# A change to a kernel

A Trainium2 kernel in raw Bass. Each change is traced through the code before it is run; then its result is given, and at the end why.

## The inputs

From the reference program:

~~~python
kernel_name = 'mk_flamingo_gated_d4_seqx_r8_5355d6'
~~~

The reference program's inputs, by name, type and shape:

~~~text
x: float32 [2, 256, 512]
ctx_4096: float32 [2, 512, 512]
g_xattn: float32 [4]
g_ffn: float32 [4]
L0_xattn_Wq: float32 [512, 4096]
L0_xattn_Wk: float32 [512, 512]
L0_xattn_Wv: float32 [512, 512]
L0_xattn_Wo: float32 [4096, 512]
L0_ffn_W_org: float32 [512, 512]
L0_ffn_lora_down: float32 [8, 512, 64]
L0_ffn_lora_up: float32 [8, 64, 512]
L0_ffn_lora_keys: float32 [8, 128]
L0_ffn_Wq: float32 [128, 512]
L1_xattn_Wq: float32 [1536, 512]
L1_xattn_Wk: float32 [384, 512]
L1_xattn_Wv: float32 [384, 512]
L1_xattn_Wo: float32 [512, 1536]
L1_ffn_route_w: float32 [8, 512]
L1_ffn_A: float32 [8, 16, 512]
L1_ffn_Bw: float32 [8, 512, 16]
L2_xattn_Wq: float32 [512, 512]
L2_xattn_Wk: float32 [512, 128]
L2_xattn_Wv: float32 [512, 128]
L2_xattn_Wo: float32 [512, 512]
L2_ffn_gate_w: float32 [1376, 512]
L2_ffn_up_w: float32 [1376, 512]
L2_ffn_down_w: float32 [512, 1376]
L2_ffn_gate_a: float32 [16, 512]
L2_ffn_gate_b: float32 [1376, 16]
L2_ffn_up_a: float32 [16, 512]
L2_ffn_up_b: float32 [1376, 16]
L2_ffn_down_a: float32 [16, 1376]
L2_ffn_down_b: float32 [512, 16]
L3_xattn_x1_scale: float32 [1]
L3_xattn_x1_zp: float32 [1]
L3_xattn_x2_scale: float32 [1]
L3_xattn_x2_zp: float32 [1]
L3_ffn_w_gate: float32 [1376, 512]
L3_ffn_w_up: float32 [1376, 512]
L3_ffn_w_down: float32 [512, 1376]
~~~

## The kernel

This version passes the check below. Parts that the changes do not touch are left out, as marked.

~~~python
from contextlib import ExitStack
import concourse.bass as bass
from concourse import mybir
ALU = mybir.AluOpType
ACT = mybir.ActivationFunctionType
AX = mybir.AxisListType
F32 = mybir.dt.float32
# ... lines 8 to 14 stand in the diff
KT = D // P
B = 2
ROWS = 512
RT = ROWS // P
CTX = 512
S = CTX + ROWS // B
VT = S // P
HI, LO = 0, 1
PAIRS = ((HI, HI), (HI, LO), (LO, HI))
FH = 1376
FT = -(-FH // P)
FPAD = FT * P
QCH = 3 * FT
MXB = 32
NQ = D // MXB
RNE = 1.5 * 2.0 ** 23
# ... lines 31 to 33 left out
class Count:
    def __init__(self, sem):
        self.sem, self.n, self.it, self.per = sem, 0, None, 0
    def enter(self, it, per):
        self.it, self.per, self.base, self.n = it, per, self.n, 0
    def leave(self, trips):
        assert self.n == self.per, (self.sem, self.n, self.per)
        self.n, self.it = self.base + trips * self.per, None
    def at(self, n):
        return n if self.it is None else self.it * self.per + (self.base + n)
    def inc(self, instruction):
        instruction.then_inc(self.sem, 1)
        self.n += 1
        return self.n
    def wait(self, engine, n=None):
        engine.wait_ge(self.sem, self.at(self.n if n is None else n))
class Attention:
    def __init__(self, tag, heads, kv, hd, tiles, first_tile, before):
        self.tag, self.heads, self.kv, self.hd = tag, heads, kv, hd
        self.g = heads // kv
        self.items = RT * heads
        self.pairs = self.items // 2
        self.scale = float(hd) ** -0.5
        inner, last = {}, {}
# ... lines 58 to 80 left out
        self.place = {j: i + 1 for i, j in enumerate(order)}
        assert len(self.place) == len(order) == 3 * kv + 3 * kv + heads + RT * heads
        self.bank = {j: 7 for j in order}
# ... lines 84 to 87 left out
        self.bank[self.tail[0]], self.bank[self.tail[1]] = 3, 6
# ... lines 89 to 112 left out
        self.before = before.after if before else dict.fromkeys(count, 0)
        self.after = {n: self.before[n] + count[n] for n in count}
A0 = Attention("l0", 32, 4, 128, (2, 5, 8, 11, 18, 21, 24, 27), 0, None)
A1 = Attention("l1", 16, 4, 96, (2, 5, 10), 8, A0)
def build(nc, t, out):
    with ExitStack() as ctx:
        sems = {}
        def sem(name):
            if name not in sems:
                sems[name] = ctx.enter_context(nc.semaphore(name))
            return sems[name]
        def sb(name, shape, dt=F32, scope=ctx):
            return scope.enter_context(nc.sbuf_tensor(name, shape, dt))
        ps = ctx.enter_context(nc.psum_tensor("ps", [P, 8, 512], F32))
        w3gu = nc.dram_tensor("w3gu", (2, FPAD, D), BF16, kind="Internal").ap()
        w3d = nc.dram_tensor("w3d", (D, FPAD), BF16, kind="Internal").ap()
        def bank(b, n=512, p=P):
            return ps[0:p, b, 0:n]
        ident = sb("ident", [P, P])
        x = sb("x", [P, RT, D])
        xT = sb("xT", [P, 2, KT, ROWS], F32R)
# ... lines 134 to 136 left out
        mv = sb("mv", [P, RT, 2])
        vare = sb("vare", [P, RT])
        rstd = sb("rstd", [P, RT])
        neghalf = sb("neghalf", [P, RT])
        one = sb("one", [P, 1])
        dve_seq = Count(sem("dve_seq"))
        rows_and_turned = sb("rows_and_turned", [P, 2, RT * D])
        xn = rows_and_turned[:, 0].rearrange("p (r n) -> p r n", r=RT)
        xTf = rows_and_turned[:, 1].rearrange("p (k n) -> p k n", k=KT)
        early = ExitStack()
        ctxT = sb("ctxT", [P, 2, KT, B * CTX], F32R, early)
        with ExitStack() as grp:
# ... lines 149 to 158 left out
            with ExitStack() as g2:
                vv0 = sb("vv0", [P, 2, B * VT, 2 * A0.hd], F32R, g2)
                worg = sb("worg", [P, KT, D], F32, g2)
                fwq = sb("fwq", [P, KT, P], F32, g2)
                w3a = sb("w3a", [P, 3 * D], F32, g2)
                fkeys = sb("fkeys", [P, 8], F32, g2)
# ... lines 165 to 177 left out
            w3scale = spare[:, 6 * D + 6 * NQ:6 * D + 6 * NQ + 3 * NQ // 2].bitcast(BF16)
# ... lines 179 to 192 stand in the diff
            coef = sb("coef", [B, 8], F32, grp)
# ... lines 194 to 200 stand in the diff
            wb = sb("wb", [P, D], F32, grp)
            top = sb("top", [P, RT, 1], F32, grp)
# ... lines 203 to 228 left out
        wdT = sb("wdT", [P, FT, D], BF16)
        identb = sb("identb", [P, P], BF16)
        amax = sb("amax", [P, 3, 64])
        minv = sb("minv", [P, 64])
        gate16 = sb("gate16", [P, 1])
# ... lines 234 to 246 stand in the diff
            fh = sb("fh", [P, D], F32, grp)
            f2gb3 = sb("f2gb3", [96, FT, 2, P], F32R, grp)
# ... lines 249 to 251 left out
            f2daT = sb("f2daT", [16, ROWS], F32, grp)
            zeros = sb("zeros", [P, D], F32R, grp)
# ... lines 254 to 260 stand in the diff
            h8 = sb("h8", [P, FPAD], F8, grp)
# ... lines 262 to 269 stand in the diff
            v.sem_inc(sem("layer_done"), 1)
        def add_to_x(r, b, gate, counter):
            nc.vector.scalar_tensor_tensor(x[:, r, :], bank(b), tg[:, gate:gate + 1], x[:, r, :],
                                           ALU.mult, ALU.add).then_inc(counter, 1)
# ... lines 274 to 281 left out
            nc.vector.tensor_scalar(vare[:], mv[:, :, 1], 1e-5, None, ALU.add).then_inc(sem("ln_var"), 1)
            v.wait_ge(sem("ln_rstd"), 1)
            for r in range(RT):
                nc.vector.tensor_scalar(xn[:, r, :], x[:, r, :], mv[:, r, 0:1], rstd[:, r:r + 1],
                                        ALU.subtract, ALU.mult).then_inc(sem("rows_ready"), 1)
        def ln_row(s, r):
            return 1 + RT * (s - 1) + r + 1
# ... lines 289 to 296 left out
            nc.vector.tensor_scalar(vare[:, r:r + 1], mv[:, r, 1:2], 1e-5, None, ALU.add).then_inc(sem("ln_var"), 1)
        def ln_row_out(v, s, r):
            v.wait_ge(sem("ln_rstd"), ln_row(s, r))
            nc.vector.tensor_scalar(xn[:, r, :], x[:, r, :], mv[:, r, 0:1], rstd[:, r:r + 1],
                                    ALU.subtract, ALU.mult).then_inc(sem("rows_ready"), 1)
# ... lines 302 to 308 left out
            g.wait_ge(sem("ln_var"), 1)
            g.wait_ge(sem("const"), 4)
            nc.gpsimd.tensor_tensor(rstd[:], vare[:], neghalf[:], ALU.pow).then_inc(sem("ln_rstd"), 1)
        def ln_pool(g, s):
            for r in range(RT):
                g.wait_ge(sem("ln_var"), ln_row(s, r))
                nc.gpsimd.tensor_tensor(rstd[:, r:r + 1], vare[:, r:r + 1], neghalf[:, r:r + 1],
                                        ALU.pow).then_inc(sem("ln_rstd"), 1)
# ... lines 317 to 321 left out
            pe.wait_ge(sem("rows_ready"), RT * u + r + 1)
# ... lines 323 to 328 left out
        def turn_between(pe, u, work):
            turn_row(pe, u, 0)
            for r in range(RT):
                if r + 1 < RT:
                    turn_row(pe, u, r + 1)
                pe.wait_ge(sem("xT_hi"), RT * u + r + 1)
                work(r)
        def turn_act(a, u, plain=False, which=range(RT)):
            for r in which:
                a.wait_ge(sem("turned"), RT * u + r + 1)
# ... lines 339 to 351 stand in the diff
        def per_block(ap):
            return ap.unsqueeze(2).to_broadcast([ap.shape[0], ap.shape[1], MXB])
        def att_wait(engine, A, name, n):
            if A.before[name] + n > 0:
                engine.wait_ge(sem(f"att_{name}"), A.before[name] + n)
        def att_sp(sp, A, u, between=None):
            def load_weights(n):
                if n in (0, A0.stored):
                    sp.wait_ge(sem("xT_hi"), RT * u + RT)
# ... lines 361 to 363 left out
            def store_weights(n):
                sp.wait_ge(sem("w3_done"), n * 4 + 4)
                gate_up = w3gu.rearrange("w (f p) n -> p f w n", p=P)
                down = w3d.rearrange("(k p) (f c) -> p f k c", p=P, c=P)
# ... lines 368 to 372 left out
            for j, entry in enumerate(A.stream):
# ... lines 374 to 395 left out
                else:
                    sp.dma_start(to[0:A.hd], t[f"{A.tag}_wo"][h]).then_inc(arrived, 16)
                if j == 2 and between:
                    between()
# ... lines 400 to 405 stand in the diff
                nc.gpsimd.tensor_tensor(w3turn[:], one[:], one[:], ALU.mult)
                nc.gpsimd.tensor_scalar(w3y[:], w3y[:], 6.0, -6.0, ALU.min, ALU.max).then_inc(sem("w3_done"), 1)
                g.wait_ge(sem("w3_done"), n * 4 + 1)
                nc.gpsimd.tensor_tensor(w3y[:], w3y[:], w3a[:], ALU.add).then_inc(sem("w3_done"), 1)
# ... lines 410 to 416 left out
            for j, entry in enumerate(A.stream):
                w, h, part = entry
                n = KT * A.hd
                if w == "k":
                    dst, src = wk[:, :, 0:n], raw[:, j % 2, 0:n]
                    att_wait(g, A, "w_full", A.place["K", h - 1, 1] if h else 0)
# ... lines 423 to 428 stand in the diff
                else:
                    dst, src = wo[0:A.hd, h % 2], raw[0:A.hd, j % 2, :]
                    att_wait(g, A, "w_full", A.place["O", h - 2, RT - 1] if h >= 2 else 0)
# ... lines 432 to 437 left out
                if entry in A.round_after:
                    round_weights(A.round_after[entry])
                if A is A1 and entry == ("o", 6, 0):
# ... lines 441 to 446 stand in the diff
            b, j = divmod(c, 3)
            return values_of[A][:, part, b * VT + 2 * j:b * VT + 2 * j + 2, :]
        def att_pe(pe, A, u):
            hd = A.hd
            vv = values_of[A]
            def wait(name, n):
                att_wait(pe, A, name, n)
# ... lines 454 to 552 left out
            pe.wait_ge(sem("xT_lo"), (u // 2 + 1) * RT)
# ... lines 554 to 582 left out
            def wait(name, n):
                att_wait(a, A, name, n)
# ... lines 585 to 624 left out
        def att_dve(v, A, gate):
            hd = A.hd
            def wait(name, n):
                att_wait(v, A, name, n)
# ... lines 629 to 709 left out
            for r in range(RT):
                what = ("O", A.heads - 1, r)
# ... lines 712 to 726 stand in the diff
                                    pattern=[[1, D]], channel_multiplier=-64).then_inc(sem("f0_member"), 1)
# ... lines 728 to 780 stand in the diff
                                 scale=1.0 / (ROWS // B) * float(P) ** -0.5).then_inc(sem("f0_qc"), 1)
# ... lines 782 to 791 stand in the diff
            v.wait_ge(sem("f0_exp"), 1)
            dve_seq.inc(nc.vector.reciprocal(soft[:, 10:11], soft[:, 9:10]))
            dve_seq.wait(v)
            nc.vector.tensor_scalar(coef[:], soft[:, 0:8], soft[:, 10:11], None, ALU.mult).then_inc(sem("f0_coef"), 1)
            v.wait_ge(sem("f0_small"), 3)
            nc.vector.tensor_copy(coefT[:], bank(2, B, 8)).then_inc(sem("f0_coefT"), 1)
            v.wait_ge(sem("f0_small"), 4)
            nc.vector.tensor_copy(spread[:], bank(3, KT * B).rearrange("p (k b) -> p k b", k=KT)).then_inc(
# ... lines 800 to 809 stand in the diff
                ln_row_dve(v, 2, r, sem("added"), 0 * RT + r + 1)
        def mlp1_sp(sp):
            att_wait(sp, A1, "w_full", A1.place["K", A1.kv - 1, 1])
# ... lines 813 to 864 left out
                add_to_x(r, 4 + r, 3, sem("added"))
                ln_row_dve(v, 4, r, sem("added"), 1 * RT + r + 1)
# ... lines 867 to 878 left out
            g.wait_ge(sem("layer_done"), 3)
# ... lines 880 to 923 left out
                pe.wait_ge(sem("xT_lo"), 2 * RT + r + 1)
# ... lines 925 to 1171 left out
            v.sem_inc(sem("rows_ready"), RT)
# ... lines 1173 to 1175 left out
                add_to_x(r, 4 + r, 4, sem("added"))
                ln_row_dve(v, 5, r, sem("added"), 2 * RT + r + 1)
        SHIFT = 6
        def mx_fp6(v, out, src, q8, slot, parts):
            nb = src.shape[1] // MXB
            peak = amax[:, slot]
            top = 7.5 * 2.0 ** -SHIFT
# ... lines 1183 to 1204 stand in the diff
# ... lines 1205 to 1212 left out
            sp.wait_ge(sem("layer_done"), 5)
# ... lines 1214 to 1245 left out
                f2_split_lo(g, "wd", n)
# ... lines 1247 to 1256 stand in the diff
                f2_split_lo(g, "wg", n)
                f2_split_lo(g, "wd", n)
        col_banks = (7, 4)
        def att3_columns_pe(pe, b):
# ... lines 1261 to 1268 stand in the diff
            pe.wait_ge(sem("xT_lo"), 4 * RT)
# ... lines 1270 to 1336 left out
            a.wait_ge(sem("layer_done"), 5)
            nc.scalar.activation(thrice(f2a[:, HI]), f2a_raw[:].unsqueeze(2).to_broadcast([P, KT, 3, 32]),
                                 ACT.Copy).then_inc(sem("f2_a_hi"), 1)
        def mlp2_loop_act(a):
            a.wait_ge(sem("f2_aT_full"), 1)
            nc.scalar.activation(f2aT[:], bank(7, 512, 96), ACT.Copy).then_inc(sem("f2_aT"), 1)
# ... lines 1343 to 1352 stand in the diff
                if j >= 2:
                    a.wait_ge(sem("f2_down"), j - 1)
                nc.scalar.activation(f2h[:, j % 2, HI], fh[:], ACT.Copy).then_inc(sem("f2_hi"), 1)
                if j + 2 < FT:
                    f2_split_hi(a, "wg", j + 2)
                if j + 1 < FT:
# ... lines 1359 to 1369 stand in the diff
            nc.vector.tensor_tensor(thrice(f2a[:, LO]), f2a_raw[:].unsqueeze(2).to_broadcast([P, KT, 3, 32]),
                                    thrice(f2a[:, HI]).bitcast(F32), ALU.subtract).then_inc(sem("f2_a_split"), 1)
        def consts3_dve(v):
            v.wait_ge(sem("l3_sz"), 16)
            two = sz[:].rearrange("p (a b) -> p a b", b=2)
            dve_seq.inc(nc.vector.reciprocal(inv[:], two[:, :, 0]))
            dve_seq.inc(nc.vector.tensor_scalar(zc[:, 0:2], two[:, :, 1], -1.0, 128.0, ALU.mult, ALU.add))
# ... lines 1377 to 1389 stand in the diff
                dve_seq.inc(nc.vector.tensor_scalar(ctxn[:], ctxn[:], inv[:, 1:2], sz[:, 3:4], ALU.mult, ALU.add))
# ... lines 1391 to 1397 left out
        def mlp2_dve(v):
# ... lines 1399 to 1401 left out
            for j in range(FT):
# ... lines 1403 to 1406 left out
                nc.vector.tensor_tensor(fh[:], bank(5), fe[:], ALU.mult).then_inc(sem("f2_h"), 1)
                v.wait_ge(sem("f2_hi"), j + 1)
                nc.vector.tensor_tensor(f2h[:, j % 2, LO], fh[:], f2h[:, j % 2, HI].bitcast(F32),
# ... lines 1410 to 1511 stand in the diff
                for k in range(KT):
# ... lines 1513 to 1515 left out
            def gate_up(r):
                pe.wait_ge(sem("m3_xT"), r + 1)
                for w in range(2):
# ... lines 1519 to 1527 stand in the diff
                            last = nc.tensor.matmul(flat(3 * w)[:, lo:hi], xqT[:, k, r * P:(r + 1) * P],
                                                    wguT[:, w, k, lo:hi], start=(k == 0), stop=(k == KT - 1))
# ... lines 1530 to 1552 stand in the diff
            gate_up(0)
# ... lines 1554 to 1560 left out
        def mlp3_act(a):
# ... lines 1562 to 1566 left out
            def exps(r):
                a.wait_ge(sem("m3_gate"), r + 1)
                if r:
# ... lines 1570 to 1585 stand in the diff
                    exps(r + 2)
        H_PARTS = [(0, 8 * P, "m3_hq"), (8 * P, FPAD, "m3_hq")]
# ... lines 1588 to 1594 stand in the diff
                v.wait_ge(sem("m3_up"), r + 1)
                nc.vector.scalar_tensor_tensor(mh[:], me[:], 16.0, flat(3), ALU.mult,
                                               ALU.mult).then_inc(sem("m3_h"), 1)
                v.wait_ge(sem("m3_h"), r + 1)
                if r >= 2:
                    v.wait_ge(sem("m3_hturned"), 2 * (r - 1))
# ... lines 1601 to 1612 stand in the diff
            hidden(1)
            add(0)
# ... lines 1615 to 1676 left out
        def _(a):
            for b in range(B):
                a.wait_ge(sem(f"ctx_loaded{b}"), 16)
                nc.scalar.activation(ctxT[:, HI, :, b * CTX:(b + 1) * CTX], ctxraw[:, :, b * CTX:(b + 1) * CTX],
                                     ACT.Copy).then_inc(sem("ctx_hi"), 1)
            a.wait_ge(sem("gates_loaded"), 16)
# ... lines 1683 to 1690 stand in the diff
            a.wait_ge(sem("w3_stored"), 32 * A1.stored)
            turn_act(a, 3, plain=True)
# ... lines 1693 to 1701 left out
            turn_act(a, 5, plain=True)
# ... lines 1703 to 1709 stand in the diff
            def split_context(b):
                cols = slice(b * CTX, (b + 1) * CTX)
# ... lines 1712 to 1803 left out
~~~

## The check

Each version is built for the chip and then run in the instruction-level simulator with its race detector on. The run must end, and the outputs must be finite and agree with the reference within bounds. A version can fail by a data race, a semaphore race, a deadlock, NaN or inf, wrong values, a read of memory that it has not written, or a refusal by the build. The simulator fills memory that was never written with NaN and refuses most reads of bytes that still belong to an earlier tile.

## Change 1, to the kernel above

~~~diff
--- before.py
+++ after.py
@@ -8,7 +8,6 @@
 F32R = mybir.dt.float32r
 BF16 = mybir.dt.bfloat16
 U32 = mybir.dt.uint32
-U16 = mybir.dt.uint16
 F8 = mybir.dt.float8e4
 P = 128
 D = 512
@@ -179,14 +178,22 @@
             w3o = spare[:, 6 * D + 8 * NQ:6 * D + 8 * NQ + 3 * D // 2].bitcast(BF16)
             small = spare[:, 6 * D + 8 * NQ + 3 * D // 2:]
             nmax, rsum, rden, w3turn = small[:, 0:32], small[:, 32:64], small[:, 64:96], small[:, 96:97]
+            with ExitStack() as g2:
+                sb("kept8", [P, 2, B * VT, 2 * A0.hd], F32, g2)
+                worg_lo = sb("worg_lo", [P, KT, D], F32R, g2)
             values_of = {A0: vv0, A1: vv1}
+        with ExitStack() as grp:
+            sb("kept7", [P, 4, 512], F32, grp)
+            worg_hi = sb("worg_hi", [P, KT, D], F32R, grp)
         with ExitStack() as grp:
             sb("kept0", [P, 12, 512], F32, grp)
             ctxraw = sb("ctxraw", [P, KT, B * CTX], F32, grp)
         with ExitStack() as grp:
-            sb("kept", [P, 12, 512], F32, grp)
+            sb("kept", [P, 16, 512], F32, grp)
             down = sb("down", [P, KT, D], F32, grp)
             up = sb("up", [P, KT, D], F32, grp)
+            downs = sb("downs", [P, 2, KT, D], F32R, grp)
+            ups = sb("ups", [P, 2, KT, D], F32R, grp)
             msum = sb("msum", [P, KT, B], F32, grp)
             qc = sb("qc", [P, B], F32, grp)
             soft = sb("soft", [B, 16], F32, grp)
@@ -194,7 +201,7 @@
             coefT = sb("coefT", [8, B], F32, grp)
             member = sb("member", [8, D], F32, grp)
             spread = sb("spread", [P, KT, B], F32, grp)
-            hT = sb("hT", [P, KT, ROWS], F32, grp)
+            hT = sb("hT", [P, 2, KT, ROWS], F32R, grp)
         with ExitStack() as grp:
             sb("kept1", [P, 2, 512], F32, grp)
             wa = sb("wa", [P, KT, 136], F32, grp)
@@ -234,13 +241,11 @@
         sz = sb("sz", [P, 4])
         inv = sb("inv", [P, 2])
         zc = sb("zc", [P, 4])
+        zs = sb("zs", [P, 4])
         q2b = sb("q2b", [P, 2 * KT, D], BF16)
         q1b = sb("q1b", [P, RT, D], BF16)
-        pick = sb("pick", [P, 66], BF16)
-        unshift = sb("unshift", [P, 1])
-        zrow = sb("zrow", [33, 2])
-        lnt = sb("lnt", [P, 3, 2 * RT])
-        peak2 = sb("peak2", [P, 3, 64, 2], BF16)
+        onesb = sb("onesb", [P, P], BF16)
+        rowc = sb("rowc", [P, RT])
         with ExitStack() as grp:
             ctxn = sb("ctxn", [P, 2 * KT, D], F32, grp)
             fe = sb("fe", [P, D], F32, grp)
@@ -254,7 +259,7 @@
             f2h = sb("f2h", [P, 2, 2, D], F32R, grp)
         with ExitStack() as grp:
             q1T = sb("q1T", [P, KT, ROWS], BF16, grp)
-            colz = sb("colz", [33, B, D], F32, grp)
+            colc = sb("colc", [P, B, D], F32, grp)
             xqT = sb("xqT", [P, KT, ROWS], BF16, grp)
             me = sb("me", [P, FPAD], F32, grp)
             mh = sb("mh", [P, FPAD], F32, grp)
@@ -262,8 +267,6 @@
             x8 = sb("x8", [P, D], F8, grp)
             hq = sb("hq", [P, 2, FPAD], BF16, grp)
             hqT = sb("hqT", [P, FT, P], BF16, grp)
-            rowz = sb("rowz", [33, RT, P], F32, grp)
-        act_seq = Count(sem("act_seq"))
         block = ctx.enter_context(nc.Block())
         def layer_done(v, counter, value):
             v.wait_ge(counter, value)
@@ -339,13 +342,13 @@
                 to = (xTf if plain else xT[:, HI])[:, :, r * P:(r + 1) * P]
                 nc.scalar.activation(to, bank(TURN_BANK.get(u, 0) + r).rearrange("p (k c) -> p k c", k=KT),
                                      ACT.Copy).then_inc(sem("xT_hi"), 1)
-        def turn_dve(v, u, which=range(RT)):
+        def turn_dve(v, u, which=range(RT), done="xT_lo"):
             for r in which:
                 v.wait_ge(sem("xT_hi"), RT * u + r + 1)
                 nc.vector.tensor_tensor(xT[:, LO, :, r * P:(r + 1) * P],
                                         bank(TURN_BANK.get(u, 0) + r).rearrange("p (k c) -> p k c", k=KT),
                                         xT[:, HI, :, r * P:(r + 1) * P].bitcast(F32),
-                                        ALU.subtract).then_inc(sem("xT_lo"), 1)
+                                        ALU.subtract).then_inc(sem(done), 1)
         EXP = 0x7F800000
         def blocks(ap):
             return ap.rearrange("p (b c) -> p b c", c=MXB)
@@ -400,6 +403,7 @@
             for entry, n in late:
                 if entry not in A.split:
                     store_weights(n)
+        base_after = {("o", h, 0): k for k, h in enumerate((22, 24, 25, 27))}
         def att_pool(g, A, layer_norm):
             def round_weights(n):
                 g.wait_ge(sem("w3_step"), n * 3 + 3)
@@ -423,6 +427,8 @@
                 elif w == "v":
                     dst, src = wv[:, :, part * n:(part + 1) * n], raw[:, j % 2, 0:n]
                     att_wait(g, A, "w_full", A.place["V", h - 2, 5] if h else 0)
+                    if A is A1 and h == 0 and part == 0:
+                        g.wait_ge(sem("f0_small"), 1)
                 elif w == "q":
                     dst, src = wq[:, h % 2, :, 0:n], raw[:, j % 2, 0:n]
                     att_wait(g, A, "w_full", A.place["Q", h - 2, 0] if h >= 2 else 0)
@@ -441,6 +447,16 @@
                     att2_split_pool(g, l2wkv, l2wkv_raw, "l2_wkv", 1)
                 if A is A1 and entry == ("o", 13, 0):
                     att2_split_pool(g, l2wq, l2wq_raw, "l2_wq", 2)
+                if A is A0 and entry in base_after:
+                    k = base_after[entry]
+                    if k == 0:
+                        att_wait(g, A, "w_full", A.place["V", 2, 5])
+                        g.wait_ge(sem("f0_worg"), 16)
+                    nc.gpsimd.tensor_tensor(worg_hi[:, k, :], worg[:, k, :], one[:].to_broadcast([P, D]),
+                                            ALU.mult).then_inc(sem("f0_worg_hi"), 1)
+                    g.wait_ge(sem("f0_worg_hi"), k + 1)
+                    nc.gpsimd.tensor_tensor(worg_lo[:, k, :], worg[:, k, :], worg_hi[:, k, :].bitcast(F32),
+                                            ALU.subtract).then_inc(sem("f0_worg_lo"), 1)
                 if j == 2:
                     layer_norm()
         def values_tile(A, part, pair, c):
@@ -712,15 +728,24 @@
                 if what in A.tail:
                     job(what)
                 ln_row_dve(v, s, r, sem("att_w"), A.before["w"] + A.place[what])
+                if A is A0 and r >= 2:
+                    turn_dve(v, 1, [r - 2], "f0_xT_lo")
         def mlp0_early_sp(sp):
             for dst, name in ((worg, "f0_worg"), (fwq, "f0_wq")):
                 sp.dma_start(dst[:], t[name].rearrange("(k p) n -> p k n", p=P)).then_inc(sem(name), 16)
             sp.dma_start(fkeys[:], t["f0_keys"]).then_inc(sem("f0_keys"), 16)
         def mlp0_sp(sp):
-            sp.wait_ge(sem("layer_done"), 1)
+            att_wait(sp, A0, "scores", A0.items)
             for dst, name in ((down, "f0_down"), (up, "f0_up")):
                 sp.dma_start(dst[:], t[name].rearrange("(k p) n -> p k n", p=P)).then_inc(sem(name), 16)
+        def mlp0_weight_lo(g, dst, raw_weights, name):
+            g.wait_ge(sem(f"{name}_hi"), 1)
+            nc.gpsimd.tensor_tensor(dst[:, LO].rearrange("p k n -> p (k n)"),
+                                    raw_weights[:].rearrange("p k n -> p (k n)"),
+                                    dst[:, HI].bitcast(F32).rearrange("p k n -> p (k n)"),
+                                    ALU.subtract).then_inc(sem(f"{name}_lo"), 1)
         def mlp0_pool(g):
+            mlp0_weight_lo(g, downs, down, "f0_down")
             nc.gpsimd.memset(member[:], 1.0).then_inc(sem("f0_member"), 1)
             g.wait_ge(sem("f0_member"), 1)
             nc.gpsimd.affine_select(out=member[:], in_=member[:], compare_op=ALU.is_ge, fill=0.0, base=0,
@@ -728,53 +753,63 @@
             g.wait_ge(sem("f0_member"), 2)
             nc.gpsimd.affine_select(out=member[:], in_=member[:], compare_op=ALU.is_ge, fill=0.0, base=63,
                                     pattern=[[-1, D]], channel_multiplier=64).then_inc(sem("f0_member"), 1)
+            mlp0_weight_lo(g, ups, up, "f0_up")
         def mlp0_pe(pe):
             def base(r):
+                pe.wait_ge(sem("f0_xT_lo"), r + 1)
                 for k in range(KT):
-                    nc.tensor.matmul(bank(4 + r), xTf[:, k, r * P:(r + 1) * P], worg[:, k, :],
-                                     start=(k == 0), stop=False)
+                    for xp, wp in PAIRS:
+                        nc.tensor.matmul(bank(4 + r), xT[:, xp, k, r * P:(r + 1) * P],
+                                         (worg_hi, worg_lo)[wp][:, k, :], start=(k == 0 and (xp, wp) == PAIRS[0]),
+                                         stop=False)
             def down_part(j):
                 if j == 3:
                     pe.wait_ge(sem("f0_spread"), 1)
                 for k in range(KT):
-                    last = nc.tensor.matmul(bank(j), down[:, k, j * P:(j + 1) * P], xTf[:, k, :],
-                                            start=(k == 0), stop=(k == KT - 1))
+                    for wp, xp in PAIRS:
+                        last = nc.tensor.matmul(bank(j), downs[:, wp, k, j * P:(j + 1) * P], xT[:, xp, k, :],
+                                                start=(k == 0 and (wp, xp) == PAIRS[0]),
+                                                stop=(k == KT - 1 and (wp, xp) == PAIRS[-1]))
                 last.then_inc(sem("f0_h"), 1)
-            def base_and_query(r):
-                if r == RT - 1:
-                    pe.wait_ge(sem("f0_msum"), 1)
-                    pe.wait_ge(sem("f0_wq"), 16)
-                    for k in range(KT):
-                        last = nc.tensor.matmul(bank(0, B), fwq[:, k, :], msum[:, k, :], start=(k == 0),
-                                                stop=(k == KT - 1))
-                    last.then_inc(sem("f0_small"), 1)
-                base(r)
-            pe.wait_ge(sem("f0_worg"), 16)
-            turn_between(pe, 1, base_and_query)
+            pe.wait_ge(sem("f0_worg_lo"), KT)
+            turn_between(pe, 1, base)
+            pe.wait_ge(sem("f0_msum"), B)
+            pe.wait_ge(sem("f0_wq"), 16)
+            for k in range(KT):
+                last = nc.tensor.matmul(bank(0, B), fwq[:, k, :], msum[:, k, :], start=(k == 0), stop=(k == KT - 1))
+            last.then_inc(sem("f0_small"), 1)
+            pe.wait_ge(sem("f0_down_lo"), 1)
+            down_part(0)
             pe.wait_ge(sem("f0_qc"), 1)
             pe.wait_ge(sem("f0_keys"), 16)
             nc.tensor.matmul(bank(1, 8, B), qc[:], fkeys[:], start=True, stop=True).then_inc(sem("f0_small"), 1)
-            pe.wait_ge(sem("f0_down"), 16)
-            down_part(0)
+            down_part(1)
             pe.wait_ge(sem("f0_coef"), 1)
             nc.tensor.transpose(bank(2, B, 8), coef[:], ident[0:B, 0:B]).then_inc(sem("f0_small"), 1)
-            down_part(1)
+            down_part(2)
             pe.wait_ge(sem("f0_coefT"), 1)
             pe.wait_ge(sem("f0_member"), 3)
             for k in range(KT):
                 last = nc.tensor.matmul(ps[:, 3, k * B:(k + 1) * B], member[:, k * P:(k + 1) * P], coefT[:],
                                         start=True, stop=True)
             last.then_inc(sem("f0_small"), 1)
-            down_part(2)
             down_part(3)
-            pe.wait_ge(sem("f0_up"), 16)
+            pe.wait_ge(sem("f0_up_lo"), 1)
             for r in range(RT):
                 for k in range(KT):
                     if r == 0 or r == 2:
                         pe.wait_ge(sem("f0_hT"), (k * B + r // 2) + 1)
-                    last = nc.tensor.matmul(bank(4 + r), hT[:, k, r * P:(r + 1) * P], up[:, k, :],
-                                            start=False, stop=(k == KT - 1))
+                    for hp, wp in PAIRS:
+                        last = nc.tensor.matmul(bank(4 + r), hT[:, hp, k, r * P:(r + 1) * P], ups[:, wp, k, :],
+                                                start=False, stop=(k == KT - 1 and (hp, wp) == PAIRS[-1]))
                 last.then_inc(sem("f0_out"), 1)
+        def mlp0_early_act(a):
+            att_wait(a, A0, "pv", A0.pairs)
+            for dst, raw_weights, name in ((downs, down, "f0_down"), (ups, up, "f0_up")):
+                a.wait_ge(sem(name), 16)
+                nc.scalar.activation(dst[:, HI].rearrange("p k n -> p (k n)"),
+                                     raw_weights[:].rearrange("p k n -> p (k n)"),
+                                     ACT.Copy).then_inc(sem(f"{name}_hi"), 1)
         def mlp0_act(a):
             a.wait_ge(sem("f0_small"), 1)
             nc.scalar.activation(qc[:], bank(0, B), ACT.Copy,
@@ -782,10 +817,21 @@
             a.wait_ge(sem("f0_nmax"), 1)
             nc.scalar.activation(soft[:, 0:8], bank(1, 8, B), ACT.Exp, bias=soft[:, 8:9],
                                  accum_out=soft[:, 9:10]).then_inc(sem("f0_exp"), 1)
+            a.wait_ge(sem("f0_spread"), 1)
+            for k in range(KT):
+                a.wait_ge(sem("f0_h"), k + 1)
+                for b in range(B):
+                    nc.scalar.activation(hT[:, HI, k, b * 256:(b + 1) * 256], ps[:, k, b * 256:(b + 1) * 256],
+                                         ACT.Copy, scale=spread[:, k, b:b + 1]).then_inc(sem("f0_hT_hi"), 1)
         def mlp0_dve(v):
-            v.wait_ge(sem("xT_hi"), RT * 2)
-            nc.vector.tensor_reduce(msum[:], xTf[:].rearrange("p k (b n) -> p k b n", b=B), AX.X,
-                                    ALU.add).then_inc(sem("f0_msum"), 1)
+            for b in range(B):
+                if b == 0:
+                    turn_dve(v, 1, [2], "f0_xT_lo")
+                else:
+                    turn_dve(v, 1, [3], "f0_xT_lo")
+                v.wait_ge(sem("f0_xT_lo"), 2 * b + 2)
+                nc.vector.tensor_reduce(msum[:, :, b], xT[:, :, :, b * 256:(b + 1) * 256].bitcast(F32).rearrange(
+                    "p s k n -> p k s n"), AX.XY, ALU.add).then_inc(sem("f0_msum"), 1)
             v.wait_ge(sem("f0_small"), 2)
             nc.vector.tensor_reduce(soft[:, 8:9], bank(1, 8, B), AX.X, ALU.max,
                                     negate=True).then_inc(sem("f0_nmax"), 1)
@@ -800,10 +846,12 @@
                 sem("f0_spread"), 1)
             v.wait_ge(sem("f0_spread"), 1)
             for k in range(KT):
-                v.wait_ge(sem("f0_h"), k + 1)
+                v.wait_ge(sem("f0_hT_hi"), B * (k + 1))
                 for b in range(B):
-                    nc.vector.tensor_scalar(hT[:, k, b * 256:(b + 1) * 256], ps[:, k, b * 256:(b + 1) * 256],
-                                            spread[:, k, b:b + 1], None, ALU.mult).then_inc(sem("f0_hT"), 1)
+                    cols = slice(b * 256, (b + 1) * 256)
+                    nc.vector.scalar_tensor_tensor(hT[:, LO, k, cols], ps[:, k, cols], spread[:, k, b:b + 1],
+                                                   hT[:, HI, k, cols].bitcast(F32), ALU.mult,
+                                                   ALU.subtract).then_inc(sem("f0_hT"), 1)
             for r in range(RT):
                 v.wait_ge(sem("f0_out"), r + 1)
                 add_to_x(r, 4 + r, 1, sem("added"))
@@ -1183,22 +1231,18 @@
             def step(ins):
                 dve_seq.inc(ins)
                 dve_seq.wait(v)
-            def pairs(ap):
-                return ap.rearrange("p (b i j) -> p b i j", i=MXB // 2, j=2)
             step(nc.vector.tensor_reduce(peak[:, 0:nb], blocks(src), AX.X, ALU.max, apply_absolute_value=True))
             step(nc.vector.tensor_scalar(peak[:, 0:nb], peak[:, 0:nb], 2.0 ** -100, None, ALU.max))
             dve_seq.inc(nc.vector.tensor_scalar(minv[:, 0:nb].bitcast(U32), peak[:, 0:nb].bitcast(U32), EXP, EXP,
                                                 ALU.bitwise_and, ALU.bitwise_xor))
-            high = peak[:, 0:nb].bitcast(U16).rearrange("p (b h) -> p b h", h=2)[:, :, 1:2].to_broadcast([P, nb, 2])
-            step(nc.vector.tensor_scalar(peak2[:, slot, 0:nb, :].bitcast(U16), high, EXP >> 16, None,
+            step(nc.vector.tensor_scalar(peak[:, 0:nb].bitcast(U32), peak[:, 0:nb].bitcast(U32), EXP, None,
                                          ALU.bitwise_and))
             for lo, hi, ready in parts:
                 b = slice(lo // MXB, hi // MXB)
-                scale = peak2[:, slot, b, :].unsqueeze(2).to_broadcast([P, (hi - lo) // MXB, MXB // 2, 2])
                 step(nc.vector.scalar_tensor_tensor(blocks(q8[:, lo:hi]), blocks(src[:, lo:hi]), 2.0 ** (1 - SHIFT),
                                                     per_block(minv[:, b]), ALU.mult, ALU.mult, saturate=False))
-                step(nc.vector.tensor_scalar(out[:, lo:hi], q8[:, lo:hi], top, -top, ALU.min, ALU.max))
-                nc.vector.tensor_tensor(pairs(out[:, lo:hi]), pairs(out[:, lo:hi]), scale,
+                step(nc.vector.tensor_scalar(q8[:, lo:hi], q8[:, lo:hi], top, -top, ALU.min, ALU.max, saturate=False))
+                nc.vector.tensor_tensor(blocks(out[:, lo:hi]), blocks(q8[:, lo:hi]), per_block(peak[:, b]),
                                         ALU.mult).then_inc(sem(ready), 1)
         W_COLS = {"wg": (0, 2 * D), "wd": (2 * D, 3 * D + 16)}
         def mlp2_early_sp(sp):
@@ -1247,10 +1291,8 @@
         def mlp2_pool(g):
             g.wait_ge(sem("layer_done"), 5)
             nc.gpsimd.memset(identb[:], 0.0).then_inc(sem("constb"), 1)
-            nc.gpsimd.memset(pick[:], 0.0).then_inc(sem("constb"), 1)
-            nc.gpsimd.memset(unshift[:], -(RNE + 128.0)).then_inc(sem("constb"), 1)
-            g.wait_ge(sem("constb"), 3)
-            nc.gpsimd.memset(pick[:, 32:33], 1.0).then_inc(sem("constb"), 1)
+            nc.gpsimd.memset(onesb[:], 1.0).then_inc(sem("constb"), 1)
+            g.wait_ge(sem("constb"), 2)
             nc.gpsimd.affine_select(out=identb[:], in_=identb[:], compare_op=ALU.not_equal, fill=1.0, base=0,
                                     pattern=[[-1, P]], channel_multiplier=1).then_inc(sem("constb"), 1)
             for n in range(2, FT):
@@ -1261,8 +1303,8 @@
             pe.wait_ge(sem("l3_qctx"), 1)
             pe.wait_ge(sem("f2_aT"), 1)
             for k in range(KT):
-                last = nc.tensor.matmul(bank(col_banks[b], 512, 33), pick[:, 32:65], q2b[:, KT * b + k, :],
-                                        start=(k == 0), stop=(k == KT - 1))
+                last = nc.tensor.matmul(bank(col_banks[b]), onesb[:], q2b[:, KT * b + k, :], start=(k == 0),
+                                        stop=(k == KT - 1))
             last.then_inc(sem("l3_col"), 1)
         def mlp2_pe(pe):
             pe.wait_ge(sem("f2_a_split"), 1)
@@ -1343,10 +1385,6 @@
             def exps(j):
                 a.wait_ge(sem("f2_gate"), j + 1)
                 nc.scalar.activation(fe[:], bank(4), ACT.Silu).then_inc(sem("f2_e"), 1)
-            def column_sums(b):
-                a.wait_ge(sem("l3_col"), b + 1)
-                nc.scalar.activation(colz[:, b, :], bank(col_banks[b], 512, 33), ACT.Identity,
-                                     bias=zrow[:, 1:2]).then_inc(sem("l3_colz"), 1)
             exps(0)
             for j in range(FT):
                 a.wait_ge(sem("f2_h"), j + 1)
@@ -1359,11 +1397,8 @@
                     exps(j + 1)
                 if j + 2 < FT:
                     f2_split_hi(a, "wd", j + 2)
-            a.wait_ge(sem("l3_consts"), 1)
-            column_sums(0)
             a.wait_ge(sem("f2_down"), FT)
             nc.scalar.activation(f2daT[:], bank(6, 512, 16), ACT.Copy).then_inc(sem("f2_daT"), 1)
-            column_sums(1)
         def mlp2_split_dve(v):
             v.wait_ge(sem("f2_a_hi"), 1)
             nc.vector.memset(zeros[:].bitcast(F32), 0.0)
@@ -1377,13 +1412,10 @@
             dve_seq.inc(nc.vector.tensor_tensor(zc[:, 2:3], sz[:, 0:1], sz[:, 2:3], ALU.mult))
             dve_seq.wait(v)
             dve_seq.inc(nc.vector.tensor_tensor(zc[:, 2:3], zc[:, 2:3], tg[:, 6:7], ALU.mult))
-            dve_seq.inc(nc.vector.memset(zrow[:], 0.0))
+            dve_seq.inc(nc.vector.tensor_scalar(zc[:, 3:4], zc[:, 0:1], zc[:, 1:2], float(D), ALU.mult, ALU.mult))
             dve_seq.wait(v)
-            dve_seq.inc(nc.vector.tensor_scalar(zrow[0:1, 0:1], zc[0:1, 0:1], 1.0, None, ALU.mult))
-            dve_seq.inc(nc.vector.tensor_scalar(zrow[32:33, 0:1], zc[32:33, 0:1], float(D), None, ALU.mult))
-            dve_seq.inc(nc.vector.tensor_scalar(zrow[32:33, 1:2], zc[32:33, 1:2], 1.0, None, ALU.mult))
+            dve_seq.inc(nc.vector.tensor_scalar(zs[:], zc[:], zc[:, 2:3], None, ALU.mult))
             dve_seq.wait(v)
-            v.sem_inc(sem("l3_consts"), 1)
         def quantise_context(v, stage):
             if stage == 0:
                 v.wait_ge(sem("l3_ctx"), 16)
@@ -1410,102 +1442,73 @@
                                         ALU.subtract).then_inc(sem("f2_lo"), 1)
                 if 2 <= j < 5:
                     quantise_context(v, j - 2)
-            def added(r):
+            for b in range(B):
+                v.wait_ge(sem("l3_col"), b + 1)
+                nc.vector.tensor_scalar(colc[:, b, :], bank(col_banks[b]), zs[:, 0:1], None,
+                                        ALU.mult).then_inc(sem("l3_colc"), 1)
+            def quantise_row(r):
+                ln_row_out(v, 6, r)
+                v.wait_ge(sem("rows_ready"), RT * 7 + r + 1)
+                dve_seq.inc(nc.vector.tensor_scalar(xn[:, r, :], xn[:, r, :], inv[:, 0:1], sz[:, 1:2],
+                                                    ALU.mult, ALU.add))
+                dve_seq.wait(v)
+                dve_seq.inc(nc.vector.tensor_scalar(xn[:, r, :], xn[:, r, :], 0.0, 255.0, ALU.max, ALU.min))
+                dve_seq.wait(v)
+                nc.vector.tensor_scalar(q1b[:, r, :], xn[:, r, :], RNE, RNE + 128.0, ALU.add,
+                                        ALU.subtract).then_inc(sem("l3_q1"), 1)
+            for r in range(RT):
                 v.wait_ge(sem("f2_out"), r + 1)
                 add_to_x(r, r, 5, sem("added"))
-            def variance(r):
                 ln_row_variance(v, 6, r, sem("added"), 3 * RT + r + 1)
-            def clamp(r):
-                v.wait_ge(sem("l3_y"), r + 1)
-                nc.vector.tensor_scalar(xn[:, r, :], xn[:, r, :], 255.0, RNE, ALU.min,
-                                        ALU.add).then_inc(sem("l3_q1"), 1)
-            added(0)
-            variance(0)
-            added(1)
-            variance(1)
-            added(2)
-            clamp(0)
-            variance(2)
-            clamp(1)
-            added(3)
-            variance(3)
-            clamp(2)
-            att3_out_dve(v, 0)
-            clamp(3)
+                if r:
+                    quantise_row(r - 1)
+            quantise_row(RT - 1)
         out_banks = (6, 7, 4, 5)
+        def row_sum(r, n=1):
+            return ps[:, r, 256:256 + n]
         def att3_pe(pe):
             def turn(r):
                 pe.wait_ge(sem("l3_q1"), r + 1)
                 for k in range(KT):
-                    last = nc.tensor.transpose(bank(r)[:, k * P:(k + 1) * P], xn[:, r, k * P:(k + 1) * P], ident[:])
+                    last = nc.tensor.transpose(bank(r, 256).bitcast(BF16)[:, k * P:(k + 1) * P],
+                                               q1b[:, r, k * P:(k + 1) * P], identb[:])
                 last.then_inc(sem("b_turned"), 1)
             def product(r):
                 pe.wait_ge(sem("b_T"), r + 1)
                 for k in range(KT):
-                    last = nc.tensor.matmul(bank(r, P, 33), pick[:, 0:33], q1T[:, k, r * P:(r + 1) * P],
+                    last = nc.tensor.matmul(row_sum(r, 2), q1T[:, k, r * P:(r + 1) * P], onesb[:, 0:2],
                                             start=(k == 0), stop=(k == KT - 1))
                 last.then_inc(sem("l3_sum"), 1)
-                pe.wait_ge(sem("l3_colz"), 1 + r // 2)
+                if r < 3:
+                    pe.wait_ge(sem("l3_colc"), min(r, 2))
                 for k in range(KT):
-                    nc.tensor.matmul(bank(out_banks[r]), q1T[:, k, r * P:(r + 1) * P],
-                                     q2b[:, KT * (r // 2) + k, :], start=(k == 0), stop=False)
-            def zero_points(r):
-                pe.wait_ge(sem("l3_rowz"), r + 1)
-                nc.tensor.matmul(bank(out_banks[r]), rowz[:, r, :], colz[:, r // 2, :], start=False,
-                                 stop=True).then_inc(sem("l3_out"), 1)
+                    last = nc.tensor.matmul(bank(out_banks[r]), q1T[:, k, r * P:(r + 1) * P],
+                                            q2b[:, KT * (r // 2) + k, :], start=(k == 0), stop=(k == KT - 1))
+                last.then_inc(sem("l3_out"), 1)
             turn(0)
             for r in range(RT):
                 if r + 1 < RT:
                     turn(r + 1)
                 product(r)
-                zero_points(r)
-        def ln_small_act(a, s, r):
-            at_ = (s - 6) * RT + r
-            a.wait_ge(sem("ln_var"), ln_row(s, r))
-            act_seq.inc(nc.scalar.activation(lnt[:, 0, at_:at_ + 1], mv[:, r, 0:1], ACT.Copy, scale=-1.0))
-            a.wait_ge(sem("ln_rstd"), ln_row(s, r))
-            return [lnt[:, n, at_:at_ + 1] for n in range(3)]
-        def att3_row_act(a, r):
-            minus_mean, scale, shift = ln_small_act(a, 6, r)
-            act_seq.inc(nc.scalar.activation(scale, rstd[:, r:r + 1], ACT.Copy, scale=inv[:, 0:1]))
-            act_seq.wait(a)
-            act_seq.inc(nc.scalar.activation(shift, minus_mean, ACT.Identity, scale=scale, bias=sz[:, 1:2]))
-            act_seq.wait(a)
-            nc.scalar.activation(xn[:, r, :], x[:, r, :], ACT.Relu, scale=scale, bias=shift).then_inc(sem("l3_y"), 1)
-        def att3_turned_act(a, r):
+        def turn_b_act(a, r):
             a.wait_ge(sem("b_turned"), r + 1)
-            nc.scalar.activation(q1T[:, :, r * P:(r + 1) * P], bank(r).rearrange("p (k c) -> p k c", k=KT),
-                                 ACT.Identity, bias=unshift[:]).then_inc(sem("b_T"), 1)
-            a.wait_ge(sem("l3_sum"), r + 1)
-            nc.scalar.activation(rowz[:, r, :], bank(r, P, 33), ACT.Identity,
-                                 bias=zrow[:, 0:1]).then_inc(sem("l3_rowz"), 1)
-        def norm3_row_act(a, r):
-            minus_mean, scale, shift = ln_small_act(a, 7, r)
-            act_seq.wait(a)
-            act_seq.inc(nc.scalar.activation(shift, minus_mean, ACT.Copy, scale=rstd[:, r:r + 1]))
-            act_seq.wait(a)
-            nc.scalar.activation(xn[:, r, :], x[:, r, :], ACT.Identity, scale=rstd[:, r:r + 1],
-                                 bias=shift).then_inc(sem("l3_xn"), 1)
-        def att3_act(a):
-            att3_row_act(a, 0)
-            att3_row_act(a, 1)
-            att3_turned_act(a, 0)
-            att3_row_act(a, 2)
-            att3_turned_act(a, 1)
-            att3_row_act(a, 3)
-            att3_turned_act(a, 2)
-            norm3_row_act(a, 0)
-            att3_turned_act(a, 3)
-            norm3_row_act(a, 1)
-        def att3_out_dve(v, r):
+            nc.scalar.activation(q1T[:, :, r * P:(r + 1) * P],
+                                 bank(r, 256).bitcast(BF16).rearrange("p (k c) -> p k c", k=KT),
+                                 ACT.Copy).then_inc(sem("b_T"), 1)
+        def att3_dve_row(v, r):
+            v.wait_ge(sem("l3_sum"), r + 1)
+            nc.vector.tensor_scalar(rowc[:, r:r + 1], row_sum(r), zs[:, 1:2], zs[:, 3:4], ALU.mult,
+                                    ALU.add).then_inc(sem("l3_rowc"), 1)
+            v.wait_ge(sem("l3_rowc"), r + 1)
+            dve_seq.inc(nc.vector.scalar_tensor_tensor(x[:, r, :], colc[:, r // 2, :], rowc[:, r:r + 1], x[:, r, :],
+                                                       ALU.add, ALU.add))
             v.wait_ge(sem("l3_out"), r + 1)
+            dve_seq.wait(v)
             nc.vector.scalar_tensor_tensor(x[:, r, :], bank(out_banks[r]), zc[:, 2:3], x[:, r, :], ALU.mult,
                                            ALU.add).then_inc(sem("l3_added"), 1)
             ln_row_variance(v, 7, r, sem("l3_added"), r + 1)
         def flat(b, n=FPAD):
             return ps[:, b:b + 3, :].rearrange("p a c -> p (a c)")[:, 0:n]
-        def down_banks(r):
-            return (7, 7) if r < RT - 1 else (1, 0)
         def mlp3_pe(pe):
             def turn(r):
                 pe.wait_ge(sem("m3_xq"), r + 1)
@@ -1519,9 +1522,7 @@
                     if r:
                         pe.wait_ge(sem(("m3_e", "m3_h")[w]), r)
                     else:
-                        pe.wait_ge(sem("l3_rowz"), RT - 1 + w)
-                        if w:
-                            pe.wait_ge(sem("l3_added"), RT)
+                        pe.wait_ge(sem(("l3_rowc", "l3_added")[w]), (3, RT)[w])
                     for lo in range(0, FPAD, 512):
                         hi = min(lo + 512, FPAD)
                         for k in range(KT):
@@ -1530,23 +1531,18 @@
                     last.then_inc(sem(("m3_gate", "m3_up")[w]), 1)
             def down(r):
                 pe.wait_ge(sem("m3_hq"), r + 1)
-                if 0 < r < RT - 1:
+                if r:
                     pe.wait_ge(sem("m3_added"), r)
-                second, result = down_banks(r)
                 for j in range(FT):
                     if j == 8 and r == RT - 1:
                         pe.wait_ge(sem("m3_hq"), RT + 1)
-                    last = nc.tensor.transpose(bank((6, second)[j // 8]).bitcast(BF16)[:, (j % 8) * P:(j % 8 + 1) * P],
+                    last = nc.tensor.transpose(ps[:, 6 + j // 8, :].bitcast(BF16)[:, (j % 8) * P:(j % 8 + 1) * P],
                                                hq[:, r % 2, j * P:(j + 1) * P], identb[:])
                     if j == 7 or j == FT - 1:
                         last.then_inc(sem("m3_hturned"), 1)
-                if r < RT - 1:
-                    pe.wait_ge(sem("m3_hT"), 2 * r + 2)
+                pe.wait_ge(sem("m3_hT"), 2 * r + 2)
                 for j in range(FT):
-                    if r == RT - 1 and j in (0, 8):
-                        pe.wait_ge(sem("m3_hT"), 2 * r + 1 + j // 8)
-                    last = nc.tensor.matmul(bank(result), hqT[:, j, :], wdT[:, j, :], start=(j == 0),
-                                            stop=(j == FT - 1))
+                    last = nc.tensor.matmul(bank(7), hqT[:, j, :], wdT[:, j, :], start=(j == 0), stop=(j == FT - 1))
                 last.then_inc(sem("m3_out"), 1)
             pe.wait_ge(sem("m3_wT"), 3 * 16)
             turn(0)
@@ -1570,16 +1566,14 @@
                     a.wait_ge(sem("m3_h"), r)
                 nc.scalar.activation(me[:], flat(0), ACT.Silu, scale=16.0).then_inc(sem("m3_e"), 1)
             turned(0)
-            norm3_row_act(a, 2)
             exps(0)
-            norm3_row_act(a, 3)
             turned(1)
             exps(1)
             for r in range(RT):
-                for n, lo, hi in ((0, 0, 8), (1, 8, FT)):
-                    a.wait_ge(sem("m3_hturned"), 2 * r + n + 1)
+                for b, lo, hi in ((6, 0, 8), (7, 8, FT)):
+                    a.wait_ge(sem("m3_hturned"), 2 * r + b - 5)
                     nc.scalar.activation(hqT[:, lo:hi, :].rearrange("p j c -> p (j c)"),
-                                         bank((6, down_banks(r)[0])[n]).bitcast(BF16)[:, 0:(hi - lo) * P],
+                                         ps[:, b, :].bitcast(BF16)[:, 0:(hi - lo) * P],
                                          ACT.Copy).then_inc(sem("m3_hT"), 1)
                 if r + 2 < RT:
                     turned(r + 2)
@@ -1588,7 +1582,7 @@
         def layer3_dve(v):
             dve_seq.inc(nc.vector.tensor_scalar(gate16[:], tg[:, 7:8], 16.0, None, ALU.mult))
             def quantise_row(r):
-                v.wait_ge(sem("l3_xn"), r + 1)
+                v.wait_ge(sem("rows_ready"), RT * 8 + r + 1)
                 mx_fp6(v, q1b[:, r, :], xn[:, r, :], x8[:], 2, [(0, D, "m3_xq")])
             def hidden(r):
                 v.wait_ge(sem("m3_e"), r + 1)
@@ -1601,12 +1595,17 @@
                 mx_fp6(v, hq[:, r % 2], mh[:], h8[:], r % 2, H_PARTS if r == RT - 1 else [(0, FPAD, "m3_hq")])
             def add(r):
                 v.wait_ge(sem("m3_out"), r + 1)
-                nc.vector.scalar_tensor_tensor(x[:, r, :], bank(down_banks(r)[1]), gate16[:], x[:, r, :], ALU.mult,
+                nc.vector.scalar_tensor_tensor(x[:, r, :], bank(7), gate16[:], x[:, r, :], ALU.mult,
                                                ALU.add).then_inc(sem("m3_added"), 1)
-            att3_out_dve(v, 1)
+            att3_dve_row(v, 0)
+            att3_dve_row(v, 1)
+            ln_row_out(v, 7, 0)
             quantise_row(0)
-            att3_out_dve(v, 2)
-            att3_out_dve(v, 3)
+            att3_dve_row(v, 2)
+            ln_row_out(v, 7, 1)
+            att3_dve_row(v, 3)
+            ln_row_out(v, 7, 2)
+            ln_row_out(v, 7, 3)
             quantise_row(1)
             hidden(0)
             quantise_row(2)
@@ -1683,8 +1682,9 @@
             nc.scalar.activation(tg[:], gates[:], ACT.Tanh).then_inc(sem("gates_ready"), 1)
             turn_act(a, 0)
             att_act(a, A0, 0)
+            mlp0_early_act(a)
             a.wait_ge(sem("w3_stored"), 32 * A0.stored)
-            turn_act(a, 1, plain=True)
+            turn_act(a, 1)
             mlp0_act(a)
             turn_act(a, 2)
             att_act(a, A1, 2)
@@ -1703,7 +1703,8 @@
             mlp2_act(a)
             turn_act(a, 6)
             mlp2_loop_act(a)
-            att3_act(a)
+            for r in range(RT):
+                turn_b_act(a, r)
             mlp3_act(a)
         @block.vector
         def _(v):
~~~

### Trace

1. The diff in its order.
- Names: `U16` goes.
- SBUF overlays: `kept8`/`worg_lo`, `kept7`/`worg_hi`. `kept` grows from 12 to 16 rows of 512; `downs`, `ups` and a two-part `hT` are added.
- Layer 3 buffers: `zs`, `onesb`, `rowc`, `colc` replace `pick`, `unshift`, `zrow`, `lnt`, `peak2`, `colz`, `rowz`, `act_seq`.
- `turn_dve` takes a semaphore name.
- `att_pool`: `base_after` splits `worg`; A1's first V weight waits `f0_small` 1.
- `att_dve`: turns rows 0 and 1 of u=1 into `f0_xT_lo`.
- mlp0: SP waits on scores; weight splits run on ACT and Pool; PE uses three products and a new order of `down_part`; ACT writes `hT` HI, DVE writes LO.
- `mx_fp6`: scales in fp32, clamp in `q8`.
- `mlp2_pool`: `constb` ends at 3. Column sums use `onesb`, banks 7 and 4.
- Layer 3 rows: DVE quantises, PE turns in bf16, row sums go to columns 256:258 of bank r.
- mlp3: banks 6 and 7 for every row. The ACT main block changes to match.

2. Does `turn_dve` for u=1 count correctly? `att_dve` at r=2 turns row 0 and at r=3 row 1, so `f0_xT_lo` is 2. `mlp0_dve` turns row 2 and waits 2, then row 3 and waits 4. The sum over b=0 reads columns 0:256, rows 0 and 1, both covered. `xT_lo` itself gets nothing from u=1, as before, so `(u // 2 + 1) * RT` stays 4 and 8.

3. Can DVE at r=2 block PE? It waits `xT_hi` 5, which needs ACT `turn_act(a, 1)` and PE `turn_row(pe, 1, 0)`. PE must first finish O for r=3. The two tail jobs have their own banks 3 and 6, and DVE has already done the job for r=2. The lines of `ln_row_dve` and the O waits are left out; nothing printed forms a cycle.

4. `worg` split on Pool: `worg_hi[k]` is written, `f0_worg_hi` k+1 is waited on, then `worg_lo[k]` is computed. PE waits `f0_worg_lo` KT=4, which four entries (heads 22, 24, 25, 27) give. `worg_hi` sits at bytes 8192 to 16384 of its group; the tiles beneath are in left-out lines. The guards are `w_full` for V and, in A1, `f0_small` 1, which follows all base matmuls on PE, and TensorE matmuls complete in program order.

5. `down`, `up`, `downs` and `ups` start at 32768 bytes in the group. Which attention tiles lie beneath them is left out, so whether `scores` and `pv` suffice cannot be decided from the printed lines. The total of SBUF cannot be formed either.

6. PE in `mlp0_pe`, taken bank by bank. `base(r)` writes banks 4 to 7. After `turn_between`, PE waits `f0_msum` 2, so DVE has read all four turn banks. Then the query matmul writes `bank(0, B)`, columns 0:2 of bank 0, and raises `f0_small` to 1. ACT answers in `mlp0_act`: `a.wait_ge(sem("f0_small"), 1)`, then `activation(qc[:], bank(0, B), ...)` raising `f0_qc`.

7. What does PE do next? `pe.wait_ge(sem("f0_down_lo"), 1)`, then `down_part(0)`, and only then `pe.wait_ge(sem("f0_qc"), 1)`. `down_part(0)` writes `bank(j)` = bank 0, all 512 columns and 128 partitions, with `start=True` on its first matmul. Columns 0:2 of it are the bytes ACT reads for `qc`. In the old order `f0_qc` was waited on before `down_part(0)`.

8. Does `f0_down_lo` order ACT's read anyway? It is raised by Pool `mlp0_weight_lo`, which waits `f0_down_hi`, raised by ACT in `mlp0_early_act`. In the ACT block that call stands before `turn_act(a, 1)` and `mlp0_act(a)`. So it precedes the `qc` read and says nothing of its completion. By then it is normally already raised, so PE passes at once. `f0_msum` also precedes the read. Inside `down_part`, the only wait is for j == 3. No chain from the `qc` read to `down_part(0)` exists.

9. Same test for bank 1. The key matmul writes `bank(1, 8, B)`, with `f0_small` 2. DVE reads it for `f0_nmax`, then ACT reads it for `Exp`. PE runs `down_part(1)` directly afterwards, before `f0_coef`. Nothing orders these either. Bank 2: the transpose gives `f0_small` 3, DVE copies `coefT` from `bank(2, B, 8)`, and PE runs `down_part(2)` before waiting `f0_coefT`. Also unordered. Bank 3 alone is guarded, by `if j == 3: pe.wait_ge(sem("f0_spread"), 1)`. The old order kept each `down_part(j)` one small product behind, so each wait freed the bank; the new one shifted all three forward.

10. How would it show? The Trainium skill's PSUM page says two engines on one bank and quadrant at once collide, and that the chip neither stalls nor arbitrates. Here even the bytes coincide, so the race detector has an unordered write against a read. If PE gets ahead, `qc` is also wrong, but the missing order comes first.

11. `hT`: ACT writes HI for k after `f0_h` k+1 and after `f0_spread`; DVE waits `f0_hT_hi` 2(k+1) and reads the same bank afterwards. PE waits `f0_hT` k*2 + r//2 + 1, matching the DVE order k then b. Closed.

12. `mx_fp6`: `minv` and the masked `peak` both come from the old `peak`; each later use has a `step`. The clamp 7.5 * 2^-6 fits the FP8 grid of 2^-9. Closed.

13. Layer 3 algebra: (q1 + zc0)(q2 + zc1) sums to product + zc1·row + zc0·col + 512·zc0·zc1. `zs` supplies columns 0, 1 and 3 times the scale. Correct. `rows_ready` reaches 28 before, so waits of `RT * 7 + r + 1` and `RT * 8 + r + 1` hold. `product(1)` in bank 7 waits `l3_colc` 1 and `product(2)` in bank 4 waits 2. Gate banks 0 to 2 wait `l3_rowc` 3; up banks 3 to 5 wait `l3_added` 4. Closed.

14. `constb` now ends at 3; any consumer's wait is in left-out lines. In mlp3, `down(r)` waits `m3_added` r before reusing bank 7, and `add(r - 1)` needs only `m3_out` r, so no cycle appears.

15. Ranking. The bank 0 overwrite of step 7 is met first and is missing from every schedule: no semaphore stands between ACT's `qc` read and PE's `down_part(0)`. Banks 1 and 2 repeat it. The overlay question of step 5 is only possible. The forecast is a data race in PSUM during mlp0.

Verdict before the run: it fails with a data race (chance of passing: 4 in 100).

### Result

The version failed with a data race.

~~~text
PsumBankConflict: PSUM bank conflict (core 0): Activation READ(ps) and the earlier PE WRITE(ps) both use PSUM bank 0, partitions 0-31, and nothing orders them: the earlier instruction is PE instruction #3984 and engine Activation is only synchronized with PE instructions through #3972.
Prior Instruction I-6283 :  PE Matmult out=[dt.float32@ps_set:[[4096, 128], [1, 512]]] in=[dt.float32r@xT_set+1536:[[4096, 128], [1, 512]], dt.float32r@downs_set+3584:[[4096, 128], [1, 128]]] start_tensor_calc=False stop_tensor_calc=True tile_size=(128, 128) tile_position=(0, 0)  update:S[f0_h]++1
Current Instruction I-12538 : ACT Activation wait:S[f0_small]>=1 out=[dt.float32@qc_set:[[2, 128], [1, 2]]] in=[dt.float32@ps_set:[[4096, 128], [1, 2]], 0, 0.00034526698300124393, 0] func=ActivationFunctionType.Copy  update:S[f0_qc]++1
~~~

## Trying a fix

Step 7 found it. PE #3984, incrementing `f0_h`, is the twelfth and last matmul of `down_part(0)`; #3972 is the query's last. ACT's `qc` read follows only #3972. Each `down_part(j)` must move behind the next reply wait, which also cures step 9's banks 1 and 2.

~~~diff
--- before.py
+++ after.py
@@ -779,13 +779,12 @@
                 last = nc.tensor.matmul(bank(0, B), fwq[:, k, :], msum[:, k, :], start=(k == 0), stop=(k == KT - 1))
             last.then_inc(sem("f0_small"), 1)
-            pe.wait_ge(sem("f0_down_lo"), 1)
-            down_part(0)
             pe.wait_ge(sem("f0_qc"), 1)
             pe.wait_ge(sem("f0_keys"), 16)
             nc.tensor.matmul(bank(1, 8, B), qc[:], fkeys[:], start=True, stop=True).then_inc(sem("f0_small"), 1)
-            down_part(1)
+            pe.wait_ge(sem("f0_down_lo"), 1)
+            down_part(0)
             pe.wait_ge(sem("f0_coef"), 1)
             nc.tensor.transpose(bank(2, B, 8), coef[:], ident[0:B, 0:B]).then_inc(sem("f0_small"), 1)
-            down_part(2)
+            down_part(1)
             pe.wait_ge(sem("f0_coefT"), 1)
             pe.wait_ge(sem("f0_member"), 3)
@@ -794,4 +793,5 @@
                                         start=True, stop=True)
             last.then_inc(sem("f0_small"), 1)
+            down_part(2)
             down_part(3)
             pe.wait_ge(sem("f0_up_lo"), 1)
~~~

`f0_qc` now stands before `down_part(0)`, `f0_coef` before `down_part(1)` and `f0_coefT` before `down_part(2)`; `f0_spread` still guards bank 3. None of these replies needs a `down_part`, so no cycle arises, and `f0_h` still counts banks 0 to 3 in order. The remaining risk is a hidden fault in the SBUF overlays or in counts that rest on left-out lines. Chance of passing: 85 in 100.

The patched version passed the check.

The pass confirms the new order for the simulator; the patched version was not run on a chip. It cures the fault and keeps the three products and weight splits. It gives up the changed order of the `down_part` calls: `down_part(0)` no longer overlaps ACT's `qc` reply. "Each `down_part(j)` must move" is false: 3 was already guarded by `f0_spread`, and other banks for the small products would also serve. Banks 1 and 2 were not tested alone.

## Why change 1 failed

The deciding rule is from the PSUM page and the message: accesses by two engines to one bank and quadrant must be ordered. Before the change, the wait on `f0_qc` ahead of `down_part(0)` gave that order. A chip is exposed too (not run): by the PSUM page a collision gives an error and wrong reads, and a later read would take `down_part(0)` values as the query.

The trace in hindsight. The forecast was right. Step 7 decided it, and step 8 showed that `f0_down_lo` gives no order after the `qc` read. The gap at banks 1 and 2 in step 9 stands in the failing code; the message names only bank 0, and the patched version has neither gap.

Step 5 says `down`, `up`, `downs` and `ups` "start at 32768 bytes"; only `down` does, and `up`, `downs` and `ups` start at 40960, 49152 and 65536.

Step 12's "FP8 grid of 2^-9" rests on no printed line. Step 8's "normally already raised" is a guess about timing. Steps 3, 4, 5, 6 (the turn banks), 13 (the 28) and 14 lean on left-out lines. The pass of the patched version settles the doubts of steps 3, 5 and 14 for the simulator only.

To carry over. When large products are moved ahead of waits in a chain that shares PSUM banks with small products, check for each bank that the large product's first write there is ordered after every read of the small result.
